# A change to a kernel

A Trainium2 kernel in Tile for eight cores. Each change is traced through the code before it is run; then its result is given, and at the end why.

## The inputs

From the reference program:

~~~python
kernel_name = 'mk_flamingo_gated_d2_seqx_r4_9e6c19'
~~~

The reference program's inputs, by name, type and shape, before any split over the cores:

~~~text
x: bfloat16 [4, 512, 256]
ctx_2048: bfloat16 [4, 512, 512]
g_xattn: bfloat16 [2]
g_ffn: bfloat16 [2]
L0_xattn_w_qkv: bfloat16 [768, 256]
L0_xattn_w_proj: bfloat16 [256, 256]
L0_xattn_b_proj: bfloat16 [256]
L0_ffn_Win: bfloat16 [256, 64]
L0_ffn_bin_: bfloat16 [64]
L0_ffn_W1: bfloat16 [64, 16]
L0_ffn_b1: bfloat16 [64, 16]
L0_ffn_W2: bfloat16 [64, 16]
L0_ffn_b2: bfloat16 [64]
L0_ffn_Wout: bfloat16 [64, 256]
L0_ffn_bout: bfloat16 [256]
L1_xattn_Wq: bfloat16 [256, 1024]
L1_xattn_Wkv: bfloat16 [512, 2048]
L1_xattn_null_kv: bfloat16 [2, 64]
L1_xattn_Wout: bfloat16 [1024, 256]
L1_xattn_ln_scale: bfloat16 [256]
L1_xattn_ln_bias: bfloat16 [256]
L1_ffn_Wg: bfloat16 [256, 8]
L1_ffn_bg: bfloat16 [8]
L1_ffn_W1: bfloat16 [8, 256, 1024]
L1_ffn_W2: bfloat16 [8, 1024, 256]
L1_ffn_W3: bfloat16 [8, 256, 1024]
~~~

## The kernel

This version passes the check below.

~~~python
from contextlib import ExitStack
import concourse.bass as bass
import concourse.tile as tile
from concourse import mybir, masks
from concourse.dve_ops import TENSOR_MUL_SAT
BF = mybir.dt.bfloat16
F32 = mybir.dt.float32
FH = mybir.dt.float16
I32 = mybir.dt.int32
U32 = mybir.dt.uint32
ACT = mybir.ActivationFunctionType
ALU = mybir.AluOpType
AX = mybir.AxisListType
ET = mybir.EngineType
PAIR = ("core_a", "core_b")
Z_LO, Z_HI = 1e-20, 1e30
BFMAX = 3.3895313892515355e38
GROUPS = [(0, 7), (7, 14), (14, 16)]
FORCE = False
SAFE = False
def input_shard_spec():
    return {"x": (PAIR, None, None), "ctx_2048": (PAIR, None, None)}
def forward(tc, ins, mine, outer, psO, psM, safe):
    nc = tc.nc
    DT = BF if safe else FH
    es = ExitStack()
    cst = es.enter_context(tc.sbuf_pool(name="cst", bufs=1))
    wk = es.enter_context(tc.sbuf_pool(name="wk", bufs=1))
    sm = es.enter_context(tc.sbuf_pool(name="sm", bufs=4))
    att_cm = tc.sbuf_pool(name="att", bufs=1)
    at = att_cm.__enter__()
    early_cm = tc.sbuf_pool(name="early", bufs=1, side="right")
    ea = early_cm.__enter__()
    psS_cm = tc.psum_pool(name="psS", bufs=2)
    psS = psS_cm.__enter__()
    mm = nc.tensor.matmul
    pe, ac, dv, gp = nc.tensor, nc.scalar, nc.vector, nc.gpsimd
    region = ExitStack()
    region.enter_context(tc.manual_schedule(engines={ET.PE, ET.Activation, ET.Pool}))
    zw = cst.tile([128, 512], BF, name="zw")
    dv.memset(zw[:], 0.0)
    split = [False]
    flip = [0]
    def mtag(bulk=False):
        if split[0]:
            return "m1" if bulk else "m0"
        flip[0] ^= 1
        return f"m{flip[0]}"
    def warm(k):
        if safe:
            return
        pt = psM.tile([128, 512], F32, name="pwarm", tag=mtag())
        for _ in range(k):
            mm(pt[:], zw[:, 0:128], zw[:], start=True, stop=True, skip_group_check=True)
    pid = nc.sync.partition_id()
    half = pid % 2
    xv = ins["x"][0].rearrange("(n t p) d -> n p t d", n=2, p=128)
    xin = cst.tile([128, 4, 256], BF, name="xin")
    ctx = ea.tile([128, 4, 512], BF, name="ctx")
    wqkv = ea.tile([128, 6, 256], BF, name="wqkv")
    wpr = ea.tile([128, 2, 256], BF, name="wpr")
    gg = cst.tile([128, 4], BF, name="gg")
    wsrc = ins["L0_xattn_w_qkv"].rearrange("(t p) d -> p t d", p=128)
    csrc = ins["ctx_2048"][0].rearrange("(t p) d -> p t d", p=128)
    nc.sync.dma_start(out=xin[:, 0:2, :], in_=xv[bass.ds(half, 1)].rearrange("o p t d -> p (o t) d"))
    nc.sync.dma_start(out=xin[:, 2:4, :], in_=xv[bass.ds(1 - half, 1)].rearrange("o p t d -> p (o t) d"))
    ac.dma_start(out=wqkv[:, 0:2, :], in_=wsrc[:, 0:2, :])
    ac.dma_start(out=ctx[:, :, 0:256], in_=csrc[:, :, 0:256])
    nc.sync.dma_start(out=ctx[:, :, 256:512], in_=csrc[:, :, 256:512])
    nc.sync.dma_start(out=wqkv[:, 2:6, :], in_=wsrc[:, 2:6, :])
    zc1 = cst.tile([128, 1], F32, name="zc1")
    dv.memset(zc1[:], 0.0)
    junk = cst.tile([128, 1], F32, name="junk")
    ac.activation(junk[:], zc1[:], ACT.Exp)
    wkv = ea.tile([128, 4, 2048], BF, name="wkv")
    for c0 in (0, 1024, 512, 1536):
        nc.sync.dma_start(out=wkv[:, :, c0:c0 + 512], in_=ins["L1_xattn_Wkv"].rearrange("(c p) f -> p c f", p=128)[:, :, c0:c0 + 512])
    nc.sync.dma_start(out=gg[:, 0:2], in_=ins["g_xattn"].partition_broadcast(128))
    nc.sync.dma_start(out=gg[:, 2:4], in_=ins["g_ffn"].partition_broadcast(128))
    nc.sync.dma_start(out=wpr[:], in_=ins["L0_xattn_w_proj"].rearrange("(t p) d -> p t d", p=128))
    def load(pool, name, shape, src, p0=None):
        t = pool.tile(shape, BF, name=name)
        nc.sync.dma_start(out=t[:], in_=src)
        return t
    win = load(cst, "win", [128, 2, 64], ins["L0_ffn_Win"].rearrange("(k p) m -> p k m", p=128))
    w1b = load(cst, "w1b", [64, 1024], ins["L0_ffn_W1"].rearrange("m h -> (m h)").partition_broadcast(64))
    w1k = cst.tile([65, 1024], BF, name="w1k")
    nc.sync.dma_start(out=w1k[64:65, :], in_=ins["L0_ffn_b1"].rearrange("m h -> (m h)").unsqueeze(0))
    w2c = load(cst, "w2c", [128, 8], ins["L0_ffn_W2"].rearrange("m h -> (m h)").rearrange("(j p) -> p j", p=128))
    binc = load(cst, "binc", [64, 1], ins["L0_ffn_bin_"].unsqueeze(1))
    b2c = load(cst, "b2c", [64, 1], ins["L0_ffn_b2"].unsqueeze(1))
    wo0 = load(cst, "wo0", [64, 256], ins["L0_ffn_Wout"][:, :])
    bo0 = load(cst, "bo0", [128, 256], ins["L0_ffn_bout"].partition_broadcast(128))
    bpr = load(cst, "bpr", [128, 256], ins["L0_xattn_b_proj"].partition_broadcast(128))
    wq1 = load(cst, "wq1", [128, 2, 1024], ins["L1_xattn_Wq"].rearrange("(k p) f -> p k f", p=128))
    nkr = load(ea, "nkr", [128, 64], ins["L1_xattn_null_kv"][0].partition_broadcast(128))
    nvb = load(cst, "nvb", [16, 64], ins["L1_xattn_null_kv"][1].partition_broadcast(16))
    lns = load(ea, "lns", [128, 256], ins["L1_xattn_ln_scale"].partition_broadcast(128))
    lnb = load(ea, "lnb", [128, 256], ins["L1_xattn_ln_bias"].partition_broadcast(128))
    wg = load(cst, "wg", [128, 2, 8], ins["L1_ffn_Wg"].rearrange("(k p) e -> p k e", p=128))
    bgb = load(cst, "bgb", [128, 8], ins["L1_ffn_bg"].partition_broadcast(128))
    wo1 = load(cst, "wo1", [128, 8, 256], ins["L1_xattn_Wout"].rearrange("(k p) d -> p k d", p=128))
    W1, W3, W2 = [], [], []
    for e in range(8):
        W1.append(load(cst, f"mw1_{e}", [128, 2, 1024], ins["L1_ffn_W1"][e].rearrange("(k p) h -> p k h", p=128)))
        if e < 4:
            W3.append(load(cst, f"mw3_{e}", [128, 2, 1024], ins["L1_ffn_W3"][e].rearrange("(k p) h -> p k h", p=128)))
    vaug = at.tile([128, 8, 16, 17], BF, name="vaug")
    ident = cst.tile([128, 128], BF, name="ident")
    masks.make_identity(nc, ident[:])
    identh = cst.tile([128, 128], FH, name="identh")
    dv.tensor_copy(identh[:], ident[:])
    nhalf = cst.tile([128, 4], F32, name="nhalf")
    dv.memset(nhalf[:], -0.5)
    ones = cst.tile([128, 128], BF, name="ones")
    dv.memset(ones[:], 1.0)
    zrow = cst.tile([1, 512], BF, name="zrow")
    dv.memset(zrow[:], 0.0)
    mask8 = cst.tile([128, 8], FH, name="mask8")
    mskt = cst.tile([128, 8], FH, name="mskt")
    gp.memset(mskt[:], 1.0)
    gp.affine_select(mskt[:], mskt[:], [[-16, 8]], ALU.is_ge, 0.0, base=0, channel_multiplier=1)
    gp.affine_select(mask8[:], mskt[:], [[16, 8]], ALU.is_ge, 0.0, base=15, channel_multiplier=-1)
    gp.memset(vaug[:, :, :, 16:17], 1.0)
    tg = cst.tile([128, 4], F32, name="tg")
    zall = cst.tile([128, 64], F32, name="zall")
    iof = cst.tile([128, 256], BF, name="iof")
    io8 = cst.tile([128, 8], F32, name="io8")
    ios = cst.tile([128, 2], F32, name="ios")
    onesh = cst.tile([128, 128], FH, name="onesh")
    ltrih = cst.tile([128, 128], FH, name="ltrih")
    rk0 = cst.tile([128, 256], BF, name="rk0")
    rk1 = cst.tile([128, 128], BF, name="rk1")
    def late_consts():
        gp.iota(iof[:], [[1, 256]], base=0, channel_multiplier=0, allow_small_or_imprecise_dtypes=True)
        gp.iota(io8[:], [[1, 8]], base=0, channel_multiplier=0, allow_small_or_imprecise_dtypes=True)
        gp.iota(ios[:], [[256, 2]], base=1, channel_multiplier=2, allow_small_or_imprecise_dtypes=True)
        gp.tensor_copy(onesh[:], ones[:])
        yield
        gp.affine_select(ltrih[:], onesh[:], [[1, 128]], ALU.is_gt, 0.0, base=0, channel_multiplier=-1)
        gp.tensor_tensor(rk1[:], ltrih[:], ltrih[:], ALU.add)
        gp.tensor_tensor(rk1[:], rk1[:], ident[:], ALU.add)
        yield
        gp.tensor_copy(rk0[:, 0:128], rk1[:])
        gp.tensor_scalar(rk0[:, 128:256], ones[:], 2.0, None, ALU.mult)
        yield
    def stats(src, eps):
        st = sm.tile([128, 6], F32, name="st")
        mv = sm.tile([128, 2], F32, name="mv")
        rs = sm.tile([128, 1], F32, name="rs")
        dv.bn_stats(st[:], src)
        dv.bn_aggr(mv[:], st[:])
        ve = sm.tile([128, 1], F32, name="ve")
        dv.tensor_scalar(ve[:], mv[:, 1:2], eps, None, ALU.add)
        gp.tensor_tensor(rs[:], ve[:], nhalf[:, 0:1], ALU.pow)
        return mv, rs
    def normalize(src, out, mvrs):
        mv, rs = mvrs
        dv.tensor_scalar(out, src, mv[:, 0:1], rs[:], ALU.subtract, ALU.mult)
    def transpose_to(dst_fn, srcs):
        dt = srcs[0].dtype
        pt = psM.tile([128, 8, 128], dt, name="pt", tag=mtag())
        for i, s in enumerate(srcs):
            pe.transpose(pt[:, i, :], s, (identh if dt == FH else ident)[:])
        dst_fn(pt[:, 0:len(srcs), :])
    wqT = ea.tile([128, 2, 512], BF, name="wqT")
    xn0 = ea.tile([128, 4, 256], FH, name="xn0")
    xnT = ea.tile([128, 2, 512], FH, name="xnT")
    ctxT = at.tile([128, 4, 512], BF, name="ctxT")
    qz = at.tile([128, 2, 4, 4, 128], DT, name="qz")
    kT = at.tile([128, 2, 512], DT, name="kT")
    wqT0 = ea.tile([128, 2, 256], BF, name="wqT0")
    q0 = [at.tile([128, 2, 128], DT, name=f"q0_{q}") for q in range(2)]
    def trans_wq():
        transpose_to(lambda p: ac.copy(wqT0[:], p.rearrange("p (k t) c -> p k (t c)", k=2)),
                     [wqkv[:, t, 128 * k:128 * k + 128] for k in range(2) for t in range(2)])
    def trans_wkv():
        transpose_to(lambda p: dv.tensor_copy(wqT[:], p.rearrange("p (k t) c -> p k (t c)", k=2)),
                     [wqkv[:, 2 + t, 128 * k:128 * k + 128] for k in range(2) for t in range(4)])
    def trans_ctx(c, eng):
        transpose_to(lambda p: eng(ctxT[:, c:c + 2, :], p.rearrange("p (c t) k -> p c (t k)", c=2)),
                     [ctx[:, t, 128 * (c + i):128 * (c + i) + 128] for i in range(2) for t in range(4)])
    def trans_x(tp):
        transpose_to(lambda p: dv.tensor_copy(xnT[:, :, 256 * tp:256 * tp + 256], p.rearrange("p (k t) q -> p k (t q)", k=2)),
                     [xn0[:, 2 * tp + t, 128 * k:128 * k + 128] for k in range(2) for t in range(2)])
    def q_proj(qt):
        pq = psM.tile([128, 2, 128], F32, name="pq", tag=mtag())
        for ft in range(2):
            for k in range(2):
                mm(pq[:, ft, :], wqT0[:, k, 128 * ft:128 * ft + 128], xnT[:, k, 128 * qt:128 * qt + 128], start=(k == 0), stop=(k == 1))
        dv.tensor_copy(q0[qt][:], pq[:])
    def q_mask(qt, f):
        g = f % 2
        return dv.tensor_tensor(qz[:, qt, f, :, :], q0[qt][:, f // 2, :].unsqueeze(1).to_broadcast([128, 4, 128]),
                                mask8[:, 4 * g:4 * g + 4].unsqueeze(2).to_broadcast([128, 4, 128]), ALU.mult)
    warm(9)
    trans_wq()
    trans_ctx(0, ac.copy)
    warm(4)
    sts = [stats(xin[:, t, :], 1e-5) for t in range(2)]
    for t in range(2):
        normalize(xin[:, t, :], xn0[:, t, :], sts[t])
    gp.tensor_copy(vaug[:, 0:4, :, 0:16], ctx[:, :, 256:512].rearrange("p t (h d) -> p t h d", d=16))
    trans_x(0)
    warm(1)
    q_proj(0)
    first = [q_mask(0, f) for f in range(4)][-1]
    warm(1)
    wpT = cst.tile([128, 2, 256], BF, name="wpT")
    xb0 = cst.tile([128, 2, 256], BF, name="xb0")
    gsc = cst.tile([128, 256], F32, name="gsc")
    gbi = cst.tile([128, 256], F32, name="gbi")
    def prep_x():
        trans_wkv()
        with tc.issue_after(first.ins):
            sts = [stats(xin[:, t, :], 1e-5) for t in range(2, 4)]
            for t in range(2, 4):
                normalize(xin[:, t, :], xn0[:, t, :], sts[t - 2])
        yield
        trans_x(1)
        yield
        for ft in range(2):
            pk = psM.tile([128, 512], F32, name="pk", tag=mtag())
            for k in range(2):
                mm(pk[:], wqT[:, k, 128 * ft:128 * ft + 128], xnT[:, k, :], start=(k == 0), stop=(k == 1))
            dv.tensor_copy(kT[:, ft, :], pk[:])
            yield
        for tp in range(2):
            pv = psM.tile([128, 2, 256], F32, name="pv", tag=mtag())
            for t in range(2):
                for k in range(2):
                    mm(pv[:, t, :], xnT[:, k, 256 * tp + 128 * t:256 * tp + 128 * t + 128], wqT[:, k, 256:512], start=(k == 0), stop=(k == 1))
            dv.tensor_copy(vaug[:, 4 + 2 * tp:6 + 2 * tp, :, 0:16], pv[:].rearrange("p t (h d) -> p t h d", d=16))
            yield
    w2s = cst.tile([128, 8, 64], BF, name="w2s")
    bo = cst.tile([128, 256], F32, name="bo")
    sTf = cst.tile([65, 128], DT, name="sTf")
    dv.memset(sTf[64:65, :], 1.0)
    def prep_w():
        q_proj(1)
        yield
        for f in range(4):
            q_mask(1, f)
        transpose_to(lambda p: dv.tensor_copy(wpT[:], p.rearrange("p (k t) c -> p k (t c)", k=2)),
                     [wpr[:, t, 128 * k:128 * k + 128] for k in range(2) for t in range(2)])
        yield
        gp.affine_select(w1k[0:64, :], w1b[:], [[1, 64], [0, 16]], ALU.is_equal, 0.0, base=0, channel_multiplier=-1)
        yield
        for t in range(2):
            dv.scalar_tensor_tensor(xb0[:, t, :], bpr[:], tg[:, 0:1], xin[:, t, :], ALU.mult, ALU.add)
        w2t = ea.tile([128, 8, 64], BF, name="w2t")
        gp.affine_select(w2t[:], w2c[:].unsqueeze(2).to_broadcast([128, 8, 64]), [[128, 8], [-16, 64]], ALU.is_ge, 0.0, base=0, channel_multiplier=1)
        gp.affine_select(w2s[:], w2t[:], [[-128, 8], [16, 64]], ALU.is_ge, 0.0, base=15, channel_multiplier=-1)
        yield
        dv.tensor_scalar(bo[:], bo0[:], tg[:, 2:3], None, ALU.mult)
        gp.tensor_scalar(gsc[:], lns[:], tg[:, 1:2], None, ALU.mult)
        gp.tensor_scalar(gbi[:], lnb[:], tg[:, 1:2], None, ALU.mult)
        yield
    k1T = at.tile([128, 8, 512], DT, name="k1T")
    v1 = at.tile([128, 4, 16, 65], DT, name="v1")
    wqn = cst.tile([128, 2, 16], DT, name="wqn")
    pns = {}
    nvx = cst.tile([16, 16, 65], BF, name="nvx")
    def kv1():
        gp.memset(v1[:, :, :, 64:65], 1.0)
        for b in range(2):
            for t in range(4 * b, 4 * b + 4):
                pk = psM.tile([128, 512], F32, name="pk", tag=mtag(True))
                for c in range(4):
                    mm(pk[:], wkv[:, c, 128 * t:128 * t + 128], ctxT[:, c, :], start=(c == 0), stop=(c == 3))
                dv.tensor_copy(k1T[:, t, :], pk[:])
                yield
            for kt in range(4):
                pk = psM.tile([128, 512], F32, name="pk", tag=mtag(True))
                for c in range(4):
                    if b == 1 and c == 2:
                        yield
                    mm(pk[:], ctxT[:, c, 128 * kt:128 * kt + 128], wkv[:, c, 1024 + 512 * b:1024 + 512 * b + 512], start=(c == 0), stop=(c == 3))
                dv.tensor_copy(v1[:, kt, 8 * b:8 * b + 8, 0:64], pk[:].rearrange("p (h d) -> p h d", d=64))
                yield
    def nullprep():
        wqt = ea.tile([128, 2, 16, 64], DT, name="wqt")
        gp.tensor_tensor(wqt[:, 0], wq1[:, 0, :].rearrange("p (h d) -> p h d", d=64), nkr[:].unsqueeze(1).to_broadcast([128, 16, 64]), ALU.mult)
        yield
        gp.tensor_tensor(wqt[:, 1], wq1[:, 1, :].rearrange("p (h d) -> p h d", d=64), nkr[:].unsqueeze(1).to_broadcast([128, 16, 64]), ALU.mult)
        yield
        for k in range(2):
            for g in range(4):
                with nc.allow_low_precision("fp16 weights"):
                    dv.tensor_reduce(wqn[:, k, 4 * g:4 * g + 4], wqt[:, k, 4 * g:4 * g + 4], AX.X, ALU.add)
                yield
        nvt = ea.tile([16, 16, 65], BF, name="nvt")
        gp.memset(nvt[:], 1.0)
        yield
        for h in range(16):
            gp.tensor_copy(nvt[:, h, 0:64], nvb[:])
        gp.affine_select(nvx[:], nvt[:], [[1, 16], [0, 65]], ALU.is_equal, 0.0, base=0, channel_multiplier=-1)
        yield
    if safe:
        idf = cst.tile([128, 128], F32, name="idf")
        dv.tensor_copy(idf[:], ident[:])
        selc = cst.tile([128, 4, 32], F32, name="selc")
        dv.memset(selc[:], 0.0)
        for g in range(4):
            dv.tensor_copy(selc[:, g, 0:32], idf[:, 32 * g:32 * g + 32])
        selh = cst.tile([128, 16], F32, name="selh")
        dv.tensor_tensor(selh[:], selc[:, 0, 0:16], selc[:, 1, 0:16], ALU.add)
        dv.tensor_tensor(selh[:], selh[:], selc[:, 2, 0:16], ALU.add)
        dv.tensor_tensor(selh[:], selh[:], selc[:, 3, 0:16], ALU.add)
        def neg_max_rows(mx, name):
            mp = cst.tile([128, 4, 32], F32, name="mp")
            dv.memset(mp[:], 0.0)
            for g in range(4):
                dv.tensor_scalar(mp[:, g, 0:16], mx, -1.0, None, ALU.mult)
            pm = psM.tile([128, 512], F32, name="pm", tag=mtag())
            mm(pm[:, 0:128], mp[:].rearrange("p a b -> p (a b)"), idf[:], start=True, stop=True)
            mT = cst.tile([128, 128], F32, name=name)
            dv.tensor_copy(mT[:], pm[:, 0:128])
            return mT
        def max0(qt):
            mx = cst.tile([128, 16], F32, name="mx0")
            for h in range(16):
                ft = h // 8
                S = psS.tile([128, 2, 512], F32, name="Sm", tag="s")
                q = qz[:, qt, h // 4, h % 4, :]
                mm(S[:, 0, :], q, ctxT[:, ft, :], start=True, stop=True)
                mm(S[:, 1, :], q, kT[:, ft, :], start=True, stop=True)
                dv.tensor_reduce(mx[:, h:h + 1], S[:].rearrange("p a b -> p (a b)"), AX.X, ALU.max)
            return neg_max_rows(mx[:], f"m0_{qt}")
        def max1(qt, q1):
            nl = cst.tile([128, 16], F32, name="nl")
            pn = psM.tile([128, 512], F32, name="pnm", tag=mtag())
            mm(pn[:, 0:16], pns[qt][:], idf[0:16, 0:16], start=True, stop=True)
            dv.tensor_copy(nl[:], pn[:, 0:16])
            mx = cst.tile([128, 16], F32, name="mx1")
            for t in range(8):
                for o in range(2):
                    S = psS.tile([128, 2, 512], F32, name="Sm", tag="s")
                    mm(S[:, 0, :], q1[:, t, o, :], k1T[:, t, :], start=True, stop=True)
                    dv.tensor_reduce(mx[:, 2 * t + o:2 * t + o + 1], S[:, 0, :], AX.X, ALU.max)
            dv.tensor_tensor(mx[:], mx[:], nl[:], ALU.max)
            return neg_max_rows(mx[:], f"m1_{qt}")
        M0, M1 = {}, {}
    OnL0 = {}
    OnL1 = {}
    q1s = {}
    def keys0(kt, ft):
        return ctxT[:, ft, 128 * kt:128 * kt + 128] if kt < 4 else kT[:, ft, 128 * (kt - 4):128 * (kt - 4) + 128]
    class Tile0:
        def __init__(s, qt, kp, f):
            s.qt, s.kp, s.f = qt, kp, f
        def scores(s):
            ft = s.f // 2
            s.S = psS.tile([128, 2, 512], F32, name="S", tag="s")
            for kk in range(2):
                mm(s.S[:, kk, :], keys0(2 * s.kp + kk, ft), qz[:, s.qt, s.f, :, :], start=True, stop=not safe, skip_group_check=safe)
                if safe:
                    for j in range(4):
                        h = 4 * s.f + j
                        mm(s.S[:, kk, 128 * j:128 * j + 128], selh[0:32, h:h + 1].to_broadcast([32, 128]), M0[s.qt][0:32, :],
                           start=False, stop=(j == 3), skip_group_check=True)
        def exp(s):
            s.P = at.tile([128, 2, 4, 128], BF, name="P", tag="P", bufs=3)
            ac.activation(s.P[:].rearrange("p a b c -> p (a b c)"), s.S[:].rearrange("p a b -> p (a b)"), ACT.Exp, scale=0.25)
        def av(s):
            qt, kp, f = s.qt, s.kp, s.f
            if kp == 0 and f == 0:
                O0[qt] = psO.tile([128, 16, 17], F32, name="O0", tag="o")
                mm(O0[qt][:].rearrange("p a b -> p (a b)"), zrow[:, 0:128], zrow[:, 0:272], start=True, stop=False, skip_group_check=True)
            O = O0[qt]
            for kk in range(2):
                for j in range(4):
                    mm(O[:, 4 * f + j, :], s.P[:, kk, j, :], vaug[:, 2 * kp + kk, 4 * f + j, :],
                       start=False, stop=(kp == 3 and f == 3 and kk == 1), skip_group_check=True)
            if kp == 3 and f == 3:
                zs = zall[:, 32 + 16 * qt:48 + 16 * qt]
                dv.tensor_copy(zs, O[:, :, 16])
                zc = sm.tile([128, 16], F32, name="zc")
                dv.reciprocal(zc[:], zs)
                OnL0[qt] = wk.tile([128, 16, 16], FH, name="On", bufs=2)
                dv.tensor_tensor(OnL0[qt][:], O[:, :, 0:16], zc[:].unsqueeze(2).to_broadcast([128, 16, 16]), ALU.mult)
    O0 = {}
    O1 = {}
    class Tile1:
        def __init__(s, qt, t):
            s.qt, s.t = qt, t
        def scores(s):
            q1 = q1s[s.qt]
            s.S = psS.tile([128, 4, 2, 128], F32, name="S1", tag="s")
            for kt in range(4):
                mm(s.S[:, kt, :, :], k1T[:, s.t, 128 * kt:128 * kt + 128], q1[:, s.t, :, :], start=True, stop=not safe, skip_group_check=safe)
                if safe:
                    for o in range(2):
                        h = 2 * s.t + o
                        mm(s.S[:, kt, o, :], selh[0:32, h:h + 1].to_broadcast([32, 128]), M1[s.qt][0:32, :],
                           start=False, stop=(o == 1), skip_group_check=True)
        def exp(s):
            if s.t == 0:
                pn = pns[s.qt]
                if safe:
                    pm = psM.tile([128, 512], F32, name="pnx", tag=mtag())
                    mm(pm[0:16, 0:128], idf[0:16, 0:16], pn[:], start=True, stop=False, skip_group_check=True)
                    mm(pm[0:16, 0:128], idf[0:16, 0:16], M1[s.qt][0:16, :], start=False, stop=True, skip_group_check=True)
                    pn = pm[0:16, 0:128]
                pnT[s.qt] = wk.tile([16, 128], BF, name="pnT")
                ac.activation(pnT[s.qt][:], pn if safe else pn[:], ACT.Exp, scale=0.125)
            s.P = at.tile([128, 4, 2, 128], BF, name="P1", tag="P", bufs=3)
            ac.activation(s.P[:].rearrange("p a b c -> p (a b c)"), s.S[:].rearrange("p a b c -> p (a b c)"), ACT.Exp, scale=0.125)
        def av(s):
            qt = s.qt
            s.open = (None, 0)
            if s.t == 0:
                OnL1[qt] = wk.tile([128, 16, 64], DT, name="On1")
            for o in range(2):
                h = 2 * s.t + o
                gi = [i for i, (a, b) in enumerate(GROUPS) if a <= h < b][0]
                a, b = GROUPS[gi]
                if h == a:
                    Ot = psO.tile([128, 512], F32, name="O1", tag="o")
                    O1[gi] = Ot
                    mm(Ot[:, 0:65 * (b - a)], pnT[qt][:], nvx[:, a:b, :], start=True, stop=False, skip_group_check=True)
                Ov = O1[gi][:, 0:65 * (b - a)].rearrange("p (h c) -> p h c", c=65)
                for kt in range(4):
                    mm(Ov[:, h - a, :], s.P[:, kt, o, :], v1[:, kt, h, :], start=False, stop=(h == b - 1 and kt == 3), skip_group_check=True)
                s.open = (gi, 65 * (b - a)) if h < b - 1 else (None, 0)
                if h == b - 1:
                    zs = zall[:, 16 * qt + a:16 * qt + b]
                    dv.tensor_copy(zs, Ov[:, :, 64])
                    zr = sm.tile([128, 7], F32, name="zr1")
                    dv.reciprocal(zr[:, 0:b - a], zs)
                    dv.tensor_tensor(OnL1[qt][:, a:b, :], Ov[:, :, 0:64], zr[:, 0:b - a].unsqueeze(2).to_broadcast([128, b - a, 64]), ALU.mult)
                    if gi < 2:
                        later(1, lambda gi=gi: out_transposes(qt, gi))
    pnT = {}
    OTs = {}
    BATCH = [(0, 3), (3, 7), (7, 8)]
    def out_transposes(qt, gi):
        if gi == 0:
            OTs[qt] = wk.tile([128, 8, 128], DT, name="OT")
        a, b = BATCH[gi]
        Onf = OnL1[qt][:].rearrange("p h d -> p (h d)")
        transpose_to(lambda p: dv.tensor_copy(OTs[qt][:, a:b, :], p), [Onf[:, 128 * k:128 * k + 128] for k in range(a, b)])
    x2bs = {}
    q1z = [at.tile([128, 8, 2, 128], DT, name=f"q1z{q}") for q in range(2)]
    for q in range(2):
        for o in range(2):
            gp.memset(q1z[q][64 - 64 * o:128 - 64 * o, :, o, :], 0.0)
    def mid(qt):
        O0T = wk.tile([128, 2, 128], FH, name="O0T")
        Of = OnL0[qt][:].rearrange("p h d -> p (h d)")
        transpose_to(lambda p: dv.tensor_copy(O0T[:], p), [Of[:, 0:128], Of[:, 128:256]])
        yield
        pp = psM.tile([128, 512], F32, name="pp", tag=mtag())
        for f in range(2):
            mm(pp[:, 0:256], O0T[:, f, :], wpT[:, f, :], start=(f == 0), stop=(f == 1))
        x1 = wk.tile([128, 256], F32, name="x1")
        dv.scalar_tensor_tensor(x1[:], pp[:, 0:256], tg[:, 0:1], xb0[:, qt, :], ALU.mult, ALU.add)
        sts = stats(x1[:], 1e-5)
        x1b = wk.tile([128, 256], F32, name="x1b")
        gp.tensor_tensor(x1b[:], x1[:], bo[:], ALU.add)
        xn = wk.tile([128, 256], FH, name="xn")
        normalize(x1[:], xn[:], sts)
        yield
        yield
        if qt == 1:
            yield
        xT = wk.tile([128, 2, 128], FH, name="xT")
        transpose_to(lambda p: dv.tensor_copy(xT[:], p), [xn[:, 0:128], xn[:, 128:256]])
        yield
        ps = psM.tile([128, 512], F32, name="ps", tag=mtag())
        for k in range(2):
            mm(ps[0:64, 0:128], win[:, k, :], xT[:, k, :], start=(k == 0), stop=(k == 1))
        dv.tensor_scalar(sTf[0:64, :], ps[0:64, 0:128], binc[:], None, ALU.add)
        yield
        hT = wk.tile([128, 8, 128], DT, name="hT")
        for jg in range(2):
            ph = psM.tile([128, 4, 128], F32, name="ph", tag=mtag())
            for j in range(4):
                mm(ph[:, j, :], w1k[:, 128 * (4 * jg + j):128 * (4 * jg + j) + 128], sTf[:], start=True, stop=True)
            dv.tensor_scalar(hT[:, 4 * jg:4 * jg + 4, :], ph[:], 0.0, None, ALU.max)
            yield
        pg = psM.tile([128, 512], F32, name="pgf", tag=mtag())
        for j in range(8):
            mm(pg[0:64, 0:128], w2s[:, j, :], hT[:, j, :], start=(j == 0), stop=(j == 7))
        gT = wk.tile([64, 128], DT, name="gT")
        dv.tensor_scalar(gT[:], pg[0:64, 0:128], b2c[:], None, ALU.add)
        yield
        po = psM.tile([128, 512], F32, name="po", tag=mtag())
        mm(po[:, 0:256], gT[:], wo0[:], start=True, stop=True)
        x2 = wk.tile([128, 256], F32, name="x2")
        dv.scalar_tensor_tensor(x2[:], po[:, 0:256], tg[:, 2:3], x1b[:], ALU.mult, ALU.add)
        sts = stats(x2[:], 1e-5)
        x2bs[qt] = wk.tile([128, 256], F32, name="x2b", bufs=2)
        gp.tensor_tensor(x2bs[qt][:], x2[:], gbi[:], ALU.add)
        xn2 = wk.tile([128, 256], FH, name="xn2")
        normalize(x2[:], xn2[:], sts)
        yield
        yield
        if qt == 1:
            yield
        xT2 = wk.tile([128, 2, 128], FH, name="xT2")
        transpose_to(lambda p: dv.tensor_copy(xT2[:], p), [xn2[:, 0:128], xn2[:, 128:256]])
        yield
        q1 = q1z[qt]
        for t4 in range(2):
            pq = psM.tile([128, 4, 128], F32, name="pq1", tag=mtag())
            for t in range(4):
                for k in range(2):
                    mm(pq[:, t, :], wq1[:, k, 128 * (4 * t4 + t):128 * (4 * t4 + t) + 128], xT2[:, k, :], start=(k == 0), stop=(k == 1))
            for o in range(2):
                r = slice(64 * o, 64 * o + 64)
                (ac.copy if o else dv.tensor_copy)(q1[r, 4 * t4:4 * t4 + 4, o, :], pq[r])
            if t4 == 0:
                yield
        pn = psM.tile([128, 512], F32, name="pn", tag=mtag())
        for k in range(2):
            mm(pn[0:16, 0:128], wqn[:, k, :], xT2[:, k, :], start=(k == 0), stop=(k == 1))
        pns[qt] = wk.tile([16, 128], F32, name="pns", bufs=2)
        dv.tensor_copy(pns[qt][:], pn[0:16, 0:128])
        q1s[qt] = q1
        if safe:
            M1[qt] = max1(qt, q1)
        yield
    T = {}
    def tail(qt):
        pp = psM.tile([128, 512], F32, name="pp1", tag=mtag())
        for k in range(7):
            mm(pp[:, 0:256], OTs[qt][:, k, :], wo1[:, k, :], start=(k == 0), stop=False)
        out_transposes(qt, 2)
        mm(pp[:, 0:256], OTs[qt][:, 7, :], wo1[:, 7, :], start=False, stop=True)
        mv, rs = stats(pp[:, 0:256], 1e-6)
        a1 = wk.tile([128, 256], F32, name="a1")
        dv.scalar_tensor_tensor(a1[:], pp[:, 0:256], mv[:, 0:1], gsc[:], ALU.subtract, ALU.mult)
        x3 = wk.tile([128, 256], F32, name="x3")
        dv.scalar_tensor_tensor(x3[:], a1[:], rs[:], x2bs[qt][:], ALU.mult, ALU.add)
        yield
        X = wk.tile([128, 256], FH, name="X", bufs=2)
        normalize(x3[:], X[:], stats(x3[:], 1e-5))
        yield
        XT = wk.tile([128, 2, 128], FH, name="XT")
        transpose_to(lambda p: dv.tensor_copy(XT[:], p), [X[:, 0:128], X[:, 128:256]])
        x3b = wk.tile([128, 256], F32, name="x3b", bufs=2)
        yield
        pl = psM.tile([128, 512], F32, name="pl", tag=mtag())
        for k in range(2):
            mm(pl[:, 0:8], XT[:, k, :], wg[:, k, :], start=(k == 0), stop=(k == 1))
        lg = sm.tile([128, 8], F32, name="lg")
        dv.tensor_tensor(lg[:], pl[:, 0:8], bgb[:], ALU.add)
        mx = sm.tile([128, 8], F32, name="mx")
        ix = sm.tile([128, 8], U32, name="ix")
        dv.max_with_indices(mx[:], ix[:], lg[:])
        ixf = sm.tile([128, 2], F32, name="ixf")
        dv.tensor_copy(ixf[:], ix[:, 0:2])
        oh1 = sm.tile([128, 8], F32, name="oh1")
        dv.tensor_scalar(oh1[:], io8[:], ixf[:, 0:1], None, ALU.is_equal)
        oh2 = sm.tile([128, 8], F32, name="oh2")
        dv.tensor_scalar(oh2[:], io8[:], ixf[:, 1:2], None, ALU.is_equal)
        M = sm.tile([128, 8], BF, name="M")
        dv.tensor_tensor(M[:], oh1[:], oh2[:], ALU.add)
        dm = sm.tile([128, 1], F32, name="dm")
        dv.tensor_tensor(dm[:], mx[:, 0:1], mx[:, 1:2], ALU.subtract)
        th = sm.tile([128, 1], F32, name="th")
        ac.activation(th[:], dm[:], ACT.Tanh, scale=0.5)
        yield
        w1 = sm.tile([128, 1], F32, name="w1")
        dv.tensor_scalar(w1[:], th[:], 0.5, 0.5, ALU.mult, ALU.add)
        w2 = sm.tile([128, 1], F32, name="w2")
        dv.tensor_scalar(w2[:], th[:], -0.5, 0.5, ALU.mult, ALU.add)
        w8 = sm.tile([128, 8], F32, name="w8")
        dv.tensor_scalar(w8[:], oh1[:], w1[:], None, ALU.mult)
        dv.scalar_tensor_tensor(w8[:], oh2[:], w2[:], w8[:], ALU.mult, ALU.add)
        dv.scalar_tensor_tensor(x3b[:], X[:], tg[:, 3:4], x3[:], ALU.mult, ALU.add)
        T[qt] = (X, x3b, M, w8)
        yield
    def moe():
        mo = es.enter_context(tc.sbuf_pool(name="mo", bufs=1, reuse_waits="tile"))
        X, x3b, M, w8 = ([T[q][i] for q in range(2)] for i in range(4))
        gts = [mo.tile([128, 256], BF, name=f"g{i}") for i in range(5)]
        for t in gts:
            gp.memset(t[:], 0.0)
        split[0] = True
        pc = psM.tile([128, 512], F32, name="pc", tag=mtag(True))
        for t in range(2):
            mm(pc[0:1, 0:8], ones[:, 0:1], M[t][:], start=(t == 0), stop=(t == 1))
        pr = psM.tile([128, 512], F32, name="pr", tag=mtag())
        mm(pr[:, 0:8], ltrih[:], M[0][:], start=True, stop=True, skip_group_check=True)
        mm(pr[:, 8:16], ltrih[:], M[1][:], start=True, stop=False, skip_group_check=True)
        mm(pr[:, 8:16], ones[:], M[0][:], start=False, stop=True, skip_group_check=True)
        cn = sm.tile([1, 16], I32, name="cn")
        cf = sm.tile([1, 8], F32, name="cf")
        dv.tensor_scalar(cn[:, 0:8], pc[0:1, 0:8], 1.0, 256.0, ALU.max, ALU.min)
        dv.tensor_scalar(cf[:], pc[0:1, 0:8], 128.5, 255.0, ALU.is_gt, ALU.mult)
        dv.tensor_scalar(cn[:, 8:16], cf[:], 1.0, None, ALU.add)
        WHY = "clamped to 1..256 on the vector engine"
        def load_counts(ey, o):
            _, v = nc.values_load_multi_w_load_instructions(cn[0:1, o:o + 8], engines=(ey,), min_val=1, max_val=256,
                                                            skip_runtime_bounds_check_because=WHY)
            return v
        def set_shapes(eng, o, dims):
            for i in range(0, 8, 4):
                eng.move_shape([eng.shape_register(o + i + k) for k in range(4)], dims[i:i + 4])
        pos = sm.tile([128, 2, 8], F32, name="pos")
        sw = mo.tile([128, 2, 8, 256], BF, name="sw")
        for t in range(2):
            dv.scalar_tensor_tensor(pos[:, t, :], pr[:, 8 * t:8 * t + 8], 1.0, M[t][:], ALU.add, ALU.mult)
            dv.tensor_scalar(pos[:, t, :], pos[:, t, :], -1.0, None, ALU.add)
        def gather_matrix(e):
            for t in range(2):
                (dv if e < 2 else gp).tensor_scalar(sw[:, t, e, :], iof[:], pos[:, t, e:e + 1], w8[t][:, e:e + 1], ALU.is_equal, ALU.mult)
        gather_matrix(0)
        set_shapes(pe, 0, [[(1, v)] for v in load_counts(ET.PE, 0)])
        set_shapes(ac, 0, [[(1, v)] for v in load_counts(ET.Activation, 0)])
        set_shapes(dv, 8, [[(1, v)] for v in load_counts(ET.DVE, 0)])
        po = psM.tile([128, 2, 256], F32, name="pout", tag=mtag(True))
        mm(po[:].rearrange("p a b -> p (a b)"), zrow[:, 0:128], zrow[:, 0:512], start=True, stop=False, skip_group_check=True)
        xsr = [mo.tile([128, 2, 256], BF, name=f"xs{i}") for i in range(3)]
        pys, ys, sTs, codes = {}, {}, {}, {}
        def gather(e):
            rp, ra = pe.shape_register(e), ac.shape_register(e)
            pg = psM.tile([128, 2, 256], F32, name="pg", tag=mtag())
            for k in range(2):
                for t in range(2):
                    mm(pg[:, k, :].shape_from_register(rp), X[t][:, 128 * k:128 * k + 128], sw[:, t, e, :].shape_from_register(rp),
                       start=(k == 0 and t == 0), stop=(k == 1 and t == 1), skip_group_check=True)
            for k in range(2):
                ac.activation(xsr[e % 3][:, k, :].shape_from_register(ra), pg[:, k, :].shape_from_register(ra), ACT.Copy)
        def scatter_matrix(e):
            pp = psM.tile([128, 512], F32, name="pcode", tag=mtag())
            mm(pp[:, 0:256], M[0][:, e:e + 1].to_broadcast([128, 128]), rk0[:], start=True, stop=False, skip_group_check=True)
            mm(pp[:, 128:256], M[1][:, e:e + 1].to_broadcast([128, 128]), rk1[:], start=False, stop=True, skip_group_check=True)
            sTs[e] = mo.tile([128, 2, 256], BF, name="sT", bufs=3)
            codes[e] = pp
        def scatter_half(e, a):
            dv.tensor_scalar(sTs[e][:, a, :], codes[e][:, 0:256], ios[:, a:a + 1], None, ALU.is_equal)
        def hidden(u):
            e, j = divmod(u, 8)
            rp, ra, rd = pe.shape_register(e), ac.shape_register(e), dv.shape_register(8 + e)
            H = psS.tile([128, 2, 256], F32, name="H", tag="h")
            for a, W in enumerate((W1, W3)):
                for k in range(2):
                    mm(H[:, a, :].shape_from_register(rp), W[e][:, k, 128 * j:128 * j + 128], xsr[e % 3][:, k, :].shape_from_register(rp),
                       start=(a == 0 and k == 0), stop=(a == 1 and k == 1), skip_group_check=True)
            s1 = mo.tile([128, 256], BF, name="s1", bufs=4)
            ac.activation(s1[:].shape_from_register(ra), H[:, 0, :].shape_from_register(ra), ACT.Silu)
            dv.custom_op(TENSOR_MUL_SAT, out=gts[u % 5][:].shape_from_register(rd), in0=s1[:].shape_from_register(rd), in1=H[:, 1, :].shape_from_register(rd), s0=BFMAX, s1=-BFMAX)
        def down(u):
            e, j = divmod(u, 8)
            if j == 0:
                pys[e] = psO.tile([128, 2, 256], F32, name="py", tag="o")
            py, g, w = pys[e], gts[u % 5], W2[e][:, j, :]
            r2 = pe.shape_register(8 + e)
            mm(py[:, 0, :], g[:, 0:128], w, start=(j == 0), stop=False, skip_group_check=True)
            mm(py[:, 1, :].shape_from_register(r2), g[:, 128:256], w.shape_from_register(r2),
               start=False, stop=(j == 7), skip_group_check=True)
            if j == 7:
                ys[e] = mo.tile([128, 2, 256], BF, name="y", bufs=2)
                ac.copy(ys[e][:, 0, :], py[:, 0, :])
                ra2 = ac.shape_register(8 + e)
                ac.activation(ys[e][:, 1, :].shape_from_register(ra2), py[:, 1, :].shape_from_register(ra2), ACT.Copy)
        def scatter(e):
            r2 = pe.shape_register(8 + e)
            for a in range(2):
                for t in range(2):
                    o, r = po[:, t, :], ys[e][:, a, :]
                    if a == 1:
                        o, r = (v.shape_from_register(r2) for v in (o, r))
                    mm(o, sTs[e][:, a, 128 * t:128 * t + 128], r, start=False, stop=(e == 7 and a == 1 and t == 1), skip_group_check=True)
        gather_matrix(1)
        gather(0)
        LAG = 3
        for u in range(64 + LAG):
            e, j = divmod(u, 8)
            if u < 64:
                hidden(u)
                if u == 1:
                    set_shapes(pe, 8, [[(1, v)] for v in load_counts(ET.PE, 8)])
                    set_shapes(ac, 8, [[(1, v)] for v in load_counts(ET.Activation, 8)])
                if j == 0 and e < 6:
                    gather_matrix(e + 2)
            if u >= LAG:
                down(u - LAG)
            if e < 8:
                if j == 1 and e < 7:
                    gather(e + 1)
                if j == 3:
                    scatter_matrix(e)
                if j in (4, 6):
                    scatter_half(e, (j - 4) // 2)
                if j == 6 and e > 0:
                    scatter(e - 1)
        scatter(7)
        for t in range(2):
            dv.scalar_tensor_tensor(mine[:, t, :], po[:, t, :], tg[:, 3:4], x3b[t][:], ALU.mult, ALU.add)
    due = []
    step = [0]
    def later(k, fn):
        due.append((step[0] + k, fn))
    def drain(g):
        for _ in g:
            pass
    def advance(g, k=1):
        for _ in range(k):
            next(g, None)
    gx, gw, gk, gn, gl = prep_x(), prep_w(), kv1(), nullprep(), late_consts()
    gm = [mid(0), mid(1)]
    gt = [tail(0), tail(1)]
    tiles = [Tile0(q, kp, f) for q in range(2) for kp in range(4) for f in range(4)] + [Tile1(q, t) for q in range(2) for t in range(8)]
    n = len(tiles)
    def open_late():
        early_cm.__exit__(None, None, None)
        la = es.enter_context(tc.sbuf_pool(name="late", bufs=1, side="right", reuse_waits="tile"))
        for e in range(8):
            if e >= 4:
                W3.append(load(la, f"mw3_{e}", [128, 2, 1024], ins["L1_ffn_W3"][e].rearrange("(k p) h -> p k h", p=128)))
            W2.append(load(la, f"mw2_{e}", [128, 8, 256], ins["L1_ffn_W2"][e].rearrange("(k p) d -> p k d", p=128)))
    if safe:
        drain(gx)
        M0[0] = max0(0)
        M0[1] = max0(1)
    split[0] = True
    starts = {0: gx, 8: gw, 17: gm[0], 32: gm[1], 41: gt[0]}
    cur = [gx]
    tiles[0].scores()
    tiles[1].scores()
    for i in range(n):
        step[0] = i
        cur[0] = starts.get(i, cur[0])
        if i == 36:
            drain(gk)
            drain(gn)
            open_late()
            split[0] = False
        tiles[i].exp()
        need = {32: gm[0], 40: gm[1]}.get(i + 2)
        if need is not None:
            tiles[i].av()
            drain(need)
            tiles[i + 2].scores()
        else:
            if i + 2 < n:
                tiles[i + 2].scores()
            if 32 <= i < 40:
                advance(cur[0])
            tiles[i].av()
        for d in [d for d in due if d[0] <= i]:
            due.remove(d)
            d[1]()
        if i == 1:
            trans_ctx(2, dv.tensor_copy)
        elif i == 3:
            advance(cur[0])
            ac.activation(tg[:], gg[:], ACT.Tanh)
        else:
            advance(cur[0])
        if i > 8:
            advance(gl)
        if i > 12:
            advance(gn)
        if 4 <= i < 32:
            if i % 2 or i < 8:
                advance(gk)
        elif 32 <= i < 36:
            advance(gk, 2)
        if i == 16:
            drain(gw)
    for d in due:
        d[1]()
    ac.activation(junk[:], zc1[:], ACT.Silu)
    drain(gt[0])
    next(gt[1])
    ptw = psS.tile([128, 512], F32, name="ptw", tag="s")
    for _ in range(8):
        mm(ptw[:], zw[:, 0:128], zw[:], start=True, stop=True, skip_group_check=True)
    drain(gt[1])
    ptw = psS.tile([128, 512], F32, name="ptw", tag="s")
    for _ in range(4):
        mm(ptw[:], zw[:, 0:128], zw[:], start=True, stop=True, skip_group_check=True)
    flag = None
    if not safe:
        zk = cst.tile([128, 64], F32, name="zk")
        gp_ok = cst.tile([128, 64], F32, name="zok")
        gp.tensor_scalar(zk[:], zall[:], Z_LO, None, ALU.is_ge)
        gp.tensor_scalar(gp_ok[:], zall[:], Z_HI, None, ALU.is_le)
        gp.tensor_tensor(zk[:], zk[:], gp_ok[:], ALU.mult)
        zm = cst.tile([128, 1], BF, name="zm")
        dv.tensor_reduce(zm[:], zk[:], AX.X, ALU.min)
        pf = psM.tile([128, 512], F32, name="pf", tag=mtag())
        mm(pf[0:1, 0:1], zm[:], ones[:, 0:1], start=True, stop=True)
        flag = outer.tile([1, 1], I32, name="flag")
        dv.tensor_scalar(flag[:], pf[0:1, 0:1], 1e9 if FORCE else 127.5, None, ALU.is_lt)
    att_cm.__exit__(None, None, None)
    psS_cm.__exit__(None, None, None)
    psS = es.enter_context(tc.psum_pool(name="psH", bufs=4))
    region.close()
    with tc.manual_schedule(engines={ET.PE, ET.Activation, ET.DVE}):
        moe()
    es.close()
    return flag
def kernel(tc, ins, outs):
    nc = tc.nc
    ins = {k: v[tuple([slice(None)] * len(v.shape))] for k, v in ins.items()}
    out = outs[0][:, :, :]
    with (tc.sbuf_pool(name="outer", bufs=1) as outer,
          tc.psum_pool(name="psO", bufs=2) as psO, tc.psum_pool(name="psM", bufs=1) as psM):
        mine = outer.tile([128, 2, 256], BF, name="mine")
        flag = forward(tc, ins, mine, outer, psO, psM, False)
        if SAFE:
            fv = nc.values_load(flag[0:1, 0:1], min_val=0, max_val=1)
            with tc.If(fv == 1):
                forward(tc, ins, mine, outer, psO, psM, True)
        with tc.sbuf_pool(name="fin", bufs=1) as fin:
            every = fin.tile([128, 8, 2, 256], BF, name="every")
            ov = out.rearrange("b (h t p) d -> p (b h) t d", h=2, p=128)
            with tc.collective(replica_groups=[list(range(8))], shared_outs=[every[:]], sems=1) as cc:
                (recv,) = cc.sems
                cc.remote_dma_broadcast_einops(every[:], mine[:], remote_sem=recv, repeat="R p t d -> S p R t d")
                cc.wait_inc(recv, 16, acquire=[every[:]])
            nc.sync.dma_start(out=ov[:, 0:4], in_=every[:, 0:4])
            nc.scalar.dma_start(out=ov[:, 4:8], in_=every[:, 4:8])
~~~

## The check

Each version is built for the chip and then run in the instruction-level simulator with its race detector on. The run must end, and the outputs must be finite and agree with the reference within bounds. A version can fail by a data race, a semaphore race, a deadlock, NaN or inf, wrong values, a read of memory that it has not written, or a refusal by the build. The simulator fills memory that was never written with NaN and refuses most reads of bytes that still belong to an earlier tile. Tile gives a tile its slot at its first write; tiles of one tag take their slots in the order in which the code first writes them, while other ready work may be reordered; a deadlock over slots is found when the kernel is built.

## Change 1, to the kernel above

~~~diff
--- before.py
+++ after.py
@@ -16,8 +16,8 @@
 Z_LO, Z_HI = 1e-20, 1e30
 BFMAX = 3.3895313892515355e38
 GROUPS = [(0, 7), (7, 14), (14, 16)]
-FORCE = False
-SAFE = False
+FORCE = True
+SAFE = True
 def input_shard_spec():
     return {"x": (PAIR, None, None), "ctx_2048": (PAIR, None, None)}
 def forward(tc, ins, mine, outer, psO, psM, safe):
@@ -716,6 +716,7 @@
     if safe:
         drain(gx)
         M0[0] = max0(0)
+        advance(gw, 2)
         M0[1] = max0(1)
     split[0] = True
     starts = {0: gx, 8: gw, 17: gm[0], 32: gm[1], 41: gt[0]}
~~~

### Trace

1. Hunk 1 sets `FORCE = True` and `SAFE = True`: the flag threshold becomes `1e9`, and a second `forward(..., True)` is built under `tc.If(fv == 1)`, with DT = BF, new fp32 tiles in `cst`, and extra use of tags `s`, `m0` and `m1`. Hunk 2 adds `advance(gw, 2)` between `max0(0)` and `max0(1)`; it touches `q0[1]`, `qz[:, 1]`, `wpT` and the `m` tags.

2. Is the branch taken? `dv.tensor_scalar(flag[:], pf[0:1, 0:1], 1e9 if FORCE else 127.5, None, ALU.is_lt)` compares a sum of at most 128 with 1e9, so the flag is 1. The safe result overwrites `mine`, and the first pass has already run `es.close()`.

3. Who writes `qz[:, 1]` before `max0(1)`? The first `next` of `gw` runs `q_proj(1)`, which reads `xnT` columns 128..255 (from `trans_x(0)`, columns 0..255) and `wqT0`. The second runs `q_mask(1, f)` for f = 0..3 and the `wpT` transposes from the loaded `wpr`. Neither reads `tg`. `kT` is complete after `drain(gx)`, and `ctxT[:, 0:2]` comes from `trans_ctx(0, ac.copy)`. The read is covered.

4. Does the early advance disturb the loop? `gw` resumes at i = 8 with the `w1k` select, and i = 9 reads `tg`, written at i = 3. The rest is finished before `drain(gw)` at 16, which finds nothing left.

5. Is the max algebra right? `mp[:, g, 0:16]` holds -mx, so the product with `idf` gives row 32g+h = -mx[q,h]. `selh[p,h]` is 1 where p % 32 == h, so `selh[0:32, h:h+1]` broadcast picks row h and adds -mx[q,h] to every key. Columns 128j belong to h = 4f+j, which agrees with `qz[:, qt, h // 4, h % 4, :]`. For layer 1, h = 2t+o, and the null logit enters both `mx` and `pnx`.

6. Does accumulation survive in PSUM? In `Tile0`, each kk has its own bank, `start=True` covers 512 columns, then four additions follow. In `Tile1`, two kt share a bank: kt = 1's start clears the bits of kt = 0, not its data, as the Trainium skill's PSUM page states, and kt = 0 is already finished. The 32-row products all sit at row 0 and issue in order on TensorE.

7. Is `k1T` complete for `max1(0)`, drained at i = 30? `gk` advances at i = 4, 5, 6, 7 and odd 9..29: 15 steps. Steps 1–4 write t = 0..3, 5–8 write v1, 9–12 write t = 4..7. Step 12 falls at i = 23. Step 15 leaves a half-filled `pk` in `m1`, while `split` puts all of `max1` in `m0`; no slot is shared.

8. Can tag `s`, with two slots, deadlock in `max1(0)`? Tile 30's S is released by its exp; tile 31's S waits for `tiles[31].exp()`, coded later. If an `Sm` needs that slot, TensorE waits on ScalarE, whose exp(31) needs only scores already issued and a P slot freed by av(28). Nothing on ScalarE ahead of it waits on `max1`. The i = 38 case has the same shape: exp(39) has t = 7 and no matmul inside.

9. `pnx`: at i = 32 it takes `m0`; at i = 40 the tags alternate. No earlier tile of those tags is left open: each step of `gm` reads its tiles of those tags before it yields, and `gk` takes `m1` until it is drained at i = 36.

10. Space, bytes per partition: safe `cst` about 79264 + 3840 (idf 512, selc 512, selh 64, mp 512, four M tiles 2048, three small 192) = 83104; `wk` 22016; `sm` 3072; `att` 50560; `late` 49152; `outer` 1056. Total 208960 against about 208 KiB, so about 4 KB stays free. PSUM is 2 + 2 + 4 = 8 banks as before.

11. Operand types: both sides of each new matmul are fp32, and transposes pick `ident` or `identh` by source dtype. Only DT tiles move from fp16 to bf16, which loses mantissa bits in q, k and `hT`; the bounds are not printed, so a value miss remains possible. How the builder treats manual scheduling inside the If is not shown.

12. No fault is established. The riskiest new access is `max0(1)` reading `qz[:, 1]`, closed by `advance(gw, 2)`. The residual risks are bf16 rounding and the build of the conditional pass. The forecast is a pass.

Verdict before the run: it passes the check (chance of passing: 75 in 100).

### Result

The version passed the check.

## Why change 1 passed

A near version read memory that it had not written, or went out of bounds:

~~~text
concourse.bass_interp.WorkerFailure: Worker process crashed during simulation: 1 (exit code 1), 2 (exit code 1), 3 (exit code 1), 4 (exit code 1), 5 (exit code 1), 6 (exit code 1), 7 (exit code 1), 8 (exit code 1)
Worker 1 raised RuntimeError: Attempt to read data for sbuf tensor qz_2840 (id: 424) accessed memory that's potentially conflicting with
- qz_242 (line 170, id: 66)
- sT_2524 (line 631, id: 349)
~~~

From that version to this one:

~~~diff
--- before.py
+++ after.py
@@ -717,4 +717,5 @@
         drain(gx)
         M0[0] = max0(0)
+        advance(gw, 2)
         M0[1] = max0(1)
     split[0] = True
~~~

The weak place is `max0(1)`, whose score matmuls read `q = qz[:, qt, h // 4, h % 4, :]` with `qt` = 1. Only `q_mask(1, f)` writes that half, and it runs in the second step of `prep_w`, after `q_proj(1)` has filled `q0[1]`. The loop does not start `gw` until i = 8, long after both `max0` calls. The added `advance(gw, 2)` runs exactly those two steps first; their inputs (`xnT`, `wqT0`, `wpr`) are ready and neither needs `tg`.

The near version differs only by lacking that line. Its refused read of `qz_2840`, over bytes that may still belong to `qz_242` and `sT_2524`, is by elimination the matmul of `max0(1)` on the second pass's unwritten half: every other read of `qz` follows the masks that write its half. The older owners are likely the first pass's `qz` and its `sT` in `moe()`. The message does not name the reading instruction.

The rule comes from the check's statement and the message: most reads of bytes that still belong to an earlier tile are refused.

With `SAFE = False` the starting kernel never builds the safe pass and so never calls `max0`. There, tile 16's scores, issued at i = 14, come after `gw` has run its masks at i = 9.

On a chip. No chip run of this version is shown, and a pass in the simulator leaves that open.

The trace in hindsight. The forecast was right, by the right cause: step 3 traced the writer of `qz[:, 1]` to the second `next` of `gw`.

Step 11 is false: "both sides of each new matmul are fp32". The score matmuls of `max0` and `max1` take `qz` with `ctxT` or `kT`, and `q1` with `k1T`, all bf16 in the safe pass.

Step 7's 15 steps of `gk` through i = 29, with step 12 at i = 23, recount correctly, but its "drained at i = 30" is false. `gm[0]` starts at i = 17 and its thirteenth step, at i = 29, already runs `max1(0)`, before the fifteenth step of `gk`; `k1T` is complete all the same. Step 8 inherits the error: at that point the slots of tiles 30 and 31 are both still held, by exps coded later, but neither exp waits on `max1(0)`, so its conclusion of no deadlock stands. Step 10 recounts correctly: 83104 + 22016 + 3072 + 50560 + 49152 + 1056 = 208960, leaving about 3,900 bytes.

Step 11 left open the unprinted bounds and the builder's handling of manual scheduling inside the `If`. The pass settles both for this check.

To carry over. When a rarely taken path adds an early read of a buffer that a stepped generator fills, count how many steps have run before that read, and for which index. Check also that the steps moved forward need nothing written later.
